# A change to a kernel

A Trainium2 kernel in raw Bass for eight cores. Each change is traced through the code before it is run; then its result is given, and at the end why.

## The inputs

From the reference program:

~~~python
kernel_name = 'mk_seq_preln_d1_jaxref_2048_b43df5'
~~~

The reference program's inputs, by name, type and shape, before any split over the cores:

~~~text
L0_attn_x: float32 [4, 4096, 2048]
L0_attn_Wq: float32 [2048, 2048]
L0_attn_bq: float32 [2048]
L0_attn_Wk: float32 [2048, 2048]
L0_attn_bk: float32 [2048]
L0_attn_Wv: float32 [2048, 2048]
L0_attn_bv: float32 [2048]
L0_attn_Wo: float32 [2048, 2048]
L0_attn_bo: float32 [2048]
L0_ffn_w_gate: float32 [8192, 2048]
L0_ffn_w_up: float32 [8192, 2048]
L0_ffn_w_down: float32 [2048, 8192]
~~~

## The kernel

This version passes the check below. Parts that the changes do not touch are left out, as marked.

~~~python
import numpy as np
from contextlib import ExitStack
import concourse.bass as bass
import concourse.mybir as mybir
from concourse.bass_utils import run_bass_kernel_spmd
F32 = mybir.dt.float32
BF16 = mybir.dt.bfloat16
FP8 = mybir.dt.float8e4
I32 = mybir.dt.int32
AF = mybir.ActivationFunctionType
ALU = mybir.AluOpType
AX = mybir.AxisListType
D = 2048
S = 4096
NH = 16
DH = 128
DF = 8192
OWN = 2048
NIC = D // 128
NW_OWN = OWN // 512
NW_KV = S // 512
NKB = S // 128
TWO_PI = 2.0 * np.pi
CH = float(np.round(TWO_PI * 2 ** 11) * 2.0 ** -11)
CM = float(np.round((TWO_PI - CH) * 2 ** 25) * 2.0 ** -25)
CL = float(np.round((TWO_PI - CH - CM) * 2 ** 39) * 2.0 ** -39)
CR = float(np.float32(TWO_PI - CH - CM - CL))
IH = float(np.float32(1.0 / TWO_PI))
IL = float(np.float32(1.0 / TWO_PI - IH))
PH = float(np.float32(np.pi / 2))
PM2 = float(np.float32(np.pi / 2 - PH))
PL2 = float(np.float32(np.pi / 2 - PH - PM2))
PIM = float(np.nextafter(np.float32(np.pi), np.float32(0.0)))
MAGIC = float(3 * 2 ** 51)
RND = float(3 * 2 ** 22)
SCALE = float(np.float32(1.0 / np.sqrt(128.0)))
class _RInst:
    __slots__ = ("incs",)
    def __init__(self):
        self.incs = []
    def then_inc(self, sem, val=1):
        self.incs.append((sem, val))
        return self
class Rec:
    FUSE = ("tensor_tensor", "tensor_scalar", "scalar_tensor_tensor", "tensor_copy",
            "tensor_reduce", "reciprocal", "memset", "activation")
    def __init__(self, name):
        self.name = name
        self.ops = []
        self.seen = {}
    def _op(self, meth, *a, **k):
        inst = _RInst()
        self.ops.append((meth, a, k, inst))
        return inst
    def __getattr__(self, meth):
        if meth.startswith("_") or meth in ("name", "ops", "seen", "replay"):
            raise AttributeError(meth)
        return lambda *a, **k: self._op(meth, *a, **k)
# ... lines 59 to 78 left out
    def __init__(self, h, name):
        self.h = h
        self.name = name
        self.v = 0
    def inc(self, inst, n=1):
        inst.then_inc(self.h, n)
        self.v += n
        return self.v
def build_program(upto=99):
    nc = bass.Bass("TRN2", target_bir_lowering=False)
    d_xkv = nc.dram_tensor("xkv", [S, D], F32, kind="ExternalInput")
    d_WqT = nc.dram_tensor("WqT", [D, D], F32, kind="ExternalInput")
    d_WkT = nc.dram_tensor("WkT", [D, D], F32, kind="ExternalInput")
    d_WvT = nc.dram_tensor("WvT", [D, D], F32, kind="ExternalInput")
    d_WoT = nc.dram_tensor("WoT", [D, D], F32, kind="ExternalInput")
    d_bqT = nc.dram_tensor("bqT", [128, NH], F32, kind="ExternalInput")
    d_bkT = nc.dram_tensor("bkT", [128, NH], F32, kind="ExternalInput")
    d_bqS = nc.dram_tensor("bqS", [128, NH], F32, kind="ExternalInput")
    d_bkS = nc.dram_tensor("bkS", [128, NH], F32, kind="ExternalInput")
    d_bvb = nc.dram_tensor("bvb", [128, D], F32, kind="ExternalInput")
    d_bob = nc.dram_tensor("bob", [128, D], F32, kind="ExternalInput")
    d_wgT = nc.dram_tensor("wgT", [D, DF], F32, kind="ExternalInput")
    d_wuT = nc.dram_tensor("wuT", [D, DF], F32, kind="ExternalInput")
    d_wdT = nc.dram_tensor("wdT", [DF, D], F32, kind="ExternalInput")
    d_qpos = nc.dram_tensor("qpos", [1, OWN], F32, kind="ExternalInput")
    d_pos = nc.dram_tensor("pos", [1, NKB + 128], F32, kind="ExternalInput")
    d_kpos = nc.dram_tensor("kpos", [128, NKB], F32, kind="ExternalInput")
    d_jcol = nc.dram_tensor("jcol", [128, 1], F32, kind="ExternalInput")
    d_sgn = nc.dram_tensor("sgn", [128, 1], F32, kind="ExternalInput")
    d_ident = nc.dram_tensor("ident", [128, 128], F32, kind="ExternalInput")
    d_out = nc.dram_tensor("out", [OWN, D], F32, kind="ExternalOutput")
    d_xlnkv = nc.dram_tensor("xlnkv", [S, D], BF16)
    d_qT = nc.dram_tensor("qTd", [D, OWN], BF16)
    d_kT = nc.dram_tensor("kTd", [D, S], BF16)
    d_v = nc.dram_tensor("vd", [NH, 128, NKB, 128], BF16)
    d_x1 = nc.dram_tensor("x1d", [OWN, D], F32)
    d_xint = nc.dram_tensor("xintd", [OWN, D], BF16)
    d_h = nc.dram_tensor("hd", [NW_OWN, DF // 512, 128, 2048], F32)
    d_w0 = nc.dram_tensor("w0d", [16, 128, 1024], FP8)
    d_wdt = nc.dram_tensor("wdtd", [4, 8, 128, 4096], FP8)
    Y = Rec("sync")
    T = Rec("tensor")
    V = Rec("vector")
    Sc = Rec("scalar")
    G = Rec("gpsimd")
    RECS = [Y, T, V, Sc, G]
    st = ExitStack()
    sems = []
    def mksem(name):
        s = Sem(st.enter_context(nc.semaphore(name)), name)
        sems.append(s)
        return s
    sT = mksem("sT")
    sV = mksem("sV")
    sS = mksem("sS")
    sG = mksem("sG")
    dm = {n: mksem("d_" + n) for n in
          ["misc", "x0", "x1", "xt0", "xt1", "w0", "st0", "st1", "q0", "q1",
           "kv0", "kv1", "c0", "c1", "h0", "h1", "o0", "o1", "p0", "p1",
           "g0", "g1", "u0", "u1", "dd0", "dd1", "wr0", "wr1", "wr2", "tn0",
           "tn1", "wa0", "wa1", "wb0", "wb1", "gx0", "gx1", "gs0", "gs1", "gi",
           "W0", "W1", "W2", "xl0", "xl1", "xl2", "ls0", "ls1", "bv", "bv1", "bv2", "kv2", "kv3", "tw", "ts", "wg0", "wg1", "wg2", "wg3", "l0", "l1", "l2", "hs0", "hs1", "hs2", "wd0", "wd1", "wd2", "wd3",
           "xi0", "xi1", "xi2", "xi3", "ob0", "ob1", "ob2", "ob3", "vs0", "vs1", "vs2", "vs3",
           "r0", "r1", "r2"] + [f"t{w}" for w in range(8)]}
    def wait(rec, *toks):
        for sem, val in toks:
            if val > rec.seen.get(sem.name, 0):
                rec.seen[sem.name] = val
                rec.wait_ge(sem.h, val)
    def barrier_all():
        for r in RECS:
            wait(r, *[(s, s.v) for s in sems])
    sb = lambda name, shape, dt: st.enter_context(nc.sbuf_tensor(name, shape, dt))
# ... lines 152 to 163 left out
    sbA = lambda name, shape, dt: pA.enter_context(nc.sbuf_tensor(name, shape, dt))
# ... lines 165 to 170 left out
    sb01 = lambda name, shape, dt: p01.enter_context(nc.sbuf_tensor(name, shape, dt))
    g_sel = sb01("g_sel", [128, 143], BF16)
# ... lines 173 to 183 left out
    big = [st.enter_context(nc.psum_tensor(f"big{i}", [128, 1024], F32)) for i in range(2)]
    pb = [big[i // 2][:, (i % 2) * 512:(i % 2 + 1) * 512] for i in range(4)]
    pb += [st.enter_context(nc.psum_tensor(f"pb{i}", [128, 512], F32))[:] for i in (4, 5)]
    prel = [(sT, 0)] * 8
    def vop(meth, *a, **k):
        wait(V, (sV, sV.v))
        return sV.inc(getattr(V, meth)(*a, **k))
    def sop(meth, *a, **k):
        wait(Sc, (sS, sS.v))
        return sS.inc(getattr(Sc, meth)(*a, **k))
    def gop(meth, *a, **k):
        wait(G, (sG, sG.v))
        return sG.inc(getattr(G, meth)(*a, **k))
    def top(meth, *a, **k):
        return sT.inc(getattr(T, meth)(*a, **k))
    gop("memset", g_ones_row[:], 1.0)
# ... lines 200 to 217 left out
    def kv_of(n):
        if n <= LAST3:
            b = (n % 3) * 6144
            return kvR[:, b:b + 3072], kvR[:, b + 3072:b + 6144], n % 3
        b = ((n - LAST3 - 1) % 2) * 8192
        return kvR[:, b:b + 4096], kvR[:, b + 4096:b + 8192], 3 + (n - LAST3 - 1) % 2
    def load_head(n):
# ... lines 225 to 236 left out
        W = 1024 * (t + 1)
# ... lines 238 to 243 left out
    with ExitStack() as p1:
        sb1 = lambda name, shape, dt: p1.enter_context(nc.sbuf_tensor(name, shape, dt))
        banks = pb + [p1.enter_context(nc.psum_tensor(f"p1b{i}", [128, 512], F32))[:]
# ... lines 247 to 252 left out
        vo = [sb1(f"p1_vo{i}", [128, 512], BF16)[:] for i in range(2)]
# ... lines 254 to 264 left out
        NEARLY = 28
        xslot = [b % 3 if b < NEARLY else b % 2 for b in range(NKB)]
        lslot = [b % 2 if b < NEARLY else 0 for b in range(NKB)]
        def x_load(b):
            xsem[xslot[b]].inc(Sc.dma_start(xb[xslot[b]], d_xkv.ap()[b * 128:(b + 1) * 128, :]),
                               16)
        def x_load_after(b):
            later = [c for c in range(b + 1, NKB) if xslot[c] == xslot[b]]
            if later:
                x_load(later[0])
# ... lines 275 to 282 left out
        def bv_load(g, *frees):
            wait(Y, *frees)
            bvsem[g].inc(Y.dma_start(bvbuf[g], d_bvb.ap()[:, g * 512:(g + 1) * 512]), 16)
            return (bvsem[g], bvsem[g].v)
# ... lines 287 to 290 left out
        KQ = [(k, g) for k in ("k", "q") for g in range(8)]
        WV = [W0f, W1f, W2f, W1f]
        WSRC = {"v": d_WvT, "k": d_WkT, "q": d_WqT}
# ... lines 294 to 299 left out
        def W_load(u, *frees):
            wait(G, *frees)
            cw = 512 if u[0] == "v" else 256
            for part in range(4):
                src = WSRC[u[0]].ap()[part * 512:(part + 1) * 512,
                                      u[1] * cw:(u[1] + 1) * cw].rearrange(
                    "(c p) o -> p c o", p=128)
                dst = wbuf[u][:, part * 4 * cw:(part + 1) * 4 * cw].rearrange(
                    "p (c o) -> p c o", c=4)
                wsm[u].inc(G.dma_start(dst, src), 16)
            wtok[u] = (wsm[u], wsm[u].v)
# ... lines 311 to 316 left out
        wait(T, (sV, sV.v), memtok)
        top("matmul", banks[7][:, 0:1], g_ones_row[:], g_c127[:], start=True, stop=True)
        wait(T, misctok)
        top("matmul", banks[6][:, 0:128], g_ones_row[:], qposr, start=True, stop=True)
        wait(V, (sT, sT.v), misctok)
        vop("tensor_copy", g_rec127[:], banks[7][:, 0:1])
# ... lines 323 to 331 left out
        def ln_stats(b):
            sl = xslot[b]
            st3 = lnS[:, (b % 3) * 32:(b % 3 + 1) * 32]
            wait(V, (xsem[sl], xsem[sl].v))
            for i in range(4):
                sV.inc(V.bn_stats(st3[:, i * 6:(i + 1) * 6], xb[sl][:, i * 512:(i + 1) * 512]))
            vop("bn_aggr", st3[:, 24:26], st3[:, 0:24])
            vop("tensor_scalar", st3[:, 26:27], st3[:, 25:26], 1e-5, None, ALU.add)
            wait(Sc, (sV, sV.v))
            sop("activation", st3[:, 27:28], st3[:, 26:27], AF.Ln)
            sop("activation", st3[:, 28:29], st3[:, 27:28], AF.Exp, bias=0.0, scale=-0.5)
            return (sS, sS.v)
        def ln_norm(b, rtok):
            sl = xslot[b]
            so = lslot[b]
            st3 = lnS[:, (b % 3) * 32:(b % 3 + 1) * 32]
            wait(V, rtok)
            vop("scalar_tensor_tensor", st3[:, 29:30], st3[:, 24:25], -1.0, st3[:, 28:29],
                ALU.mult, ALU.mult)
# ... lines 351 to 359 left out
        def turn(b):
            so = lslot[b]
            x3 = xT[b // 4][:].rearrange("p (c t) -> p c t", c=NIC)
            toks = []
            wait(T, lntok[b], identtok)
            for half in range(2):
# ... lines 366 to 373 left out
                if half == 0:
                    wait(Sc, (sT, sT.v), *x7free[b // 4])
                    sS.inc(Sc.activation(dst, src, AF.Identity))
                    toks.append((sS, sS.v))
                else:
                    wait(V, (sT, sT.v), *x7free[b // 4])
                    sV.inc(V.tensor_copy(dst, src))
                    toks.append((sV, sV.v))
                tfree[half] = toks[-1]
            lfree[so] = (sT, sT.v)
            xttok[b] = toks
        x7free = {w: [] for w in range(NW_KV)}
        vsem = [dm["vs0"], dm["vs1"], dm["vs2"], dm["vs3"]]
        vfree = [None] * 4
        nbank = [0]
        nvo = [0]
        vlast = {}
        def v_unit(b, g):
# ... lines 392 to 395 left out
            wait(T, wtok[("v", g)], *xttok[b], bankfree[bk])
            for ic in range(NIC):
                m = T.matmul(banks[bk], xT[w][:, ic * 512 + (b % 4) * 128:
                                              ic * 512 + (b % 4 + 1) * 128],
                             wb[:, ic * 512:(ic + 1) * 512],
                             start=(ic == 0), stop=(ic == NIC - 1))
            sT.inc(m)
            vlast[g] = (sT, sT.v)
            e = nvo[0] % (4 if g < 2 else 2)
            nvo[0] += 1
            wait(V, (sT, sT.v), bvtok[g])
            if vfree[e]:
                wait(V, vfree[e])
            sV.inc(V.tensor_tensor(vo[e], banks[bk], bvbuf[g], ALU.add))
            bankfree[bk] = (sV, sV.v)
            wait(Y, (sV, sV.v))
            vsem[e].inc(Y.dma_start(
                d_v.ap()[g * 4:(g + 1) * 4, :, b, :].rearrange("h p d -> p h d"),
                vo[e].rearrange("p (h d) -> p h d", h=4)), 16)
            vfree[e] = (vsem[e], vsem[e].v)
        for b in range(NKB + 2):
            if b < NKB:
# ... lines 418 to 438 left out
        for mi, (wd, Rr, Cc) in enumerate([(d_wgT, D, DF), (d_wuT, D, DF)]):
            for ti in range(Rr // 128):
                for c in range(Cc // 1024):
                    items.append((mi, wd.ap()[ti * 128:(ti + 1) * 128, c * 1024:(c + 1) * 1024]))
        wsem = [dm["wb0"], dm["wb1"]]
        wfree = [(sV, sV.v)] * 2
        wi = [0]
        wpend = []
        def wa_load():
            k = wi[0]
            if k >= len(items):
                return
            wi[0] += 1
            sl = k % 2
            wait(Y, wfree[sl])
            wsem[sl].inc(Y.dma_start(wat[sl], items[k][1]), 16)
            wpend.append((k, (wsem[sl], wsem[sl].v)))
        def wa_reduce():
            if not wpend:
# ... lines 458 to 477 left out
        def wa_step():
            wa_reduce()
# ... lines 480 to 489 left out
        NT = NKB + 128
        def tables():
# ... lines 492 to 500 left out
            wait(T, tok, bankfree[bk], postok)
            top("matmul", banks[bk][:, 0:1], g_ones_row[:], tsm[0:1, 1:2], start=True, stop=True)
            top("matmul", banks[bk][:, 128:128 + NT], g_ones_row[:], posr, start=True,
                stop=True)
            wait(Sc, (sT, sT.v))
# ... lines 506 to 553 left out
        def table_block(b, which):
            sinP, cosP = ttab[:, NKB:NT], ttab[:, NT + NKB:2 * NT]
            tab, c0 = (Ctab, 0) if which == 0 else (Stab, 64)
            out = tab[:, b * 128:(b + 1) * 128]
            vop("tensor_scalar", out, cosP, tbase[:, c0 + b:c0 + b + 1], None, ALU.mult)
            vop("scalar_tensor_tensor", out, sinP, tbase[:, c0 + 32 + b:c0 + 33 + b], out,
                ALU.mult, ALU.add)
        bvtok[2] = bv_load(2, vfree[2], vfree[3])
        tsteps, tdone, tabq = tables(), [], list(range(NKB))
        for g in (2, 3):
# ... lines 564 to 566 left out
            for b in range(NKB):
                v_unit(b, g)
                wa_step()
                if g == 2:
                    if not tdone and next(tsteps, 1):
                        tdone.append(1)
                    for _ in range(2 if tdone else 0):
                        if tabq:
                            table_block(tabq.pop(0), 0)
                else:
                    table_block(b, 1)
            while g == 2 and tabq:
                table_block(tabq.pop(0), 0)
        vend = (sV, sV.v)
        qs = [W1f[:, i * 512:(i + 1) * 512] for i in range(2)]
        t1 = [W1f[:, 1024 + i * 512:1536 + i * 512] for i in range(2)]
        t2 = W1f[:, 2048:2560]
        ro = [W1f[:, 2560 + i * 256:2816 + i * 256].bitcast(BF16) for i in range(3)]
        sq = [W1f[:, 3328 + i * 256:3584 + i * 256].bitcast(BF16) for i in range(3)]
        ones128 = bvt[:, 256:384]
        nmk, nmq = bvt[:, 0:128], bvt[:, 128:256]
        vop("memset", bvt[:, 0:256], 0.0)
        vop("memset", ones128, 1.0)
        identf = bvt[:, 384:512]
        wait(V, identtok)
        vop("tensor_copy", identf, g_ident[:])
        nmtok = (sV, sV.v)
        pN = banks[7]
        pNfree = [(sV, sV.v)]
        qsfree = [(sV, sV.v)] * 2
        rofree = [[(sV, sV.v)]] * 3
        sqfree = [(sV, sV.v)] * 3
        rsem = [dm["r0"], dm["r1"], dm["r2"]]
        ropeq = []
        sqq = []
        normq = []
        wait(Sc, vend)
        def rope_tail():
            i, kind, h, w, nw, qtok, bk = ropeq.pop(0)
            e, e3 = i % 2, i % 3
            bT, bs = (g_bkT, g_bkS) if kind == "k" else (g_bqT, g_bqS)
            c0 = w * 512 if kind == "k" else w * 1024
            wait(V, qtok)
            sV.inc(V.scalar_tensor_tensor(t1[e], banks[bk], bT[:, h:h + 1],
                                          Ctab[:, c0:c0 + 512], ALU.add, ALU.mult))
            bankfree[bk] = (sV, sV.v)
            vop("scalar_tensor_tensor", t2, qs[e], bs[:, h:h + 1], Stab[:, c0:c0 + 512],
                ALU.add, ALU.mult)
            qsfree[e] = (sV, sV.v)
            wait(V, *rofree[e3])
            vop("tensor_tensor", ro[e3], t1[e], t2, ALU.add)
            rtok = (sV, sV.v)
            wait(Y, rtok)
            dst = d_kT if kind == "k" else d_qT
            rsem[e3].inc(Y.dma_start(
                dst.ap()[h * 128:(h + 1) * 128, w * 512:(w + 1) * 512], ro[e3]), 16)
            sqq.append((i, kind, h, w, nw, rtok, (rsem[e3], rsem[e3].v)))
        def square():
            i, kind, h, w, nw, rtok, dtok = sqq.pop(0)
            e3 = i % 3
            wait(Sc, rtok, sqfree[e3])
            sS.inc(Sc.activation(sq[e3], ro[e3], AF.Square))
            rofree[e3] = [dtok, (sS, sS.v)]
            normq.append((i, kind, h, w, nw, (sS, sS.v)))
        def norm():
            i, kind, h, w, nw, stok = normq.pop(0)
            e3 = i % 3
            wait(T, stok)
            if w == 0:
                wait(T, pNfree[0])
            top("matmul", pN, g_sel[:, 15 - w:143 - w], sq[e3],
                start=(w == 0), stop=(w == nw - 1))
            sqfree[e3] = (sT, sT.v)
            if w == nw - 1:
                wait(V, (sT, sT.v))
                nm = nmk if kind == "k" else nmq
                vop("tensor_reduce", nm[0:16, h:h + 1], pN[0:16, :], AX.X, ALU.max)
                pNfree[0] = (sV, sV.v)
        i = 0
        wlast = {}
        wait(V, vlast[3])
        wait(Sc, vlast[3])
        for gi, u in enumerate(KQ):
            kind, g = u
            wb = wbuf[u]
            nw = NW_KV if kind == "k" else NW_OWN
            if gi + 1 < len(KQ):
                W_load(KQ[gi + 1], vend if gi == 0 else wlast[gi - 1])
            if gi == 10:
                stored = [(s, s.v) for s in rsem + vsem]
            if gi == 12:
                wait(Y, wlast[7], *stored)
                for n in range(3):
                    load_head(n)
            for hh in range(2):
                h = g * 2 + hh
                for w in range(nw):
                    xw = w if kind == "k" else 2 * w
                    bk = nbank[0] % 7
                    nbank[0] += 1
                    wait(T, wtok[u], bankfree[bk])
                    for ic in range(NIC):
                        m = T.matmul(banks[bk], wb[:, ic * 256 + hh * 128:
                                                   ic * 256 + (hh + 1) * 128],
                                     xT[xw][:, ic * 512:(ic + 1) * 512],
                                     start=(ic == 0), stop=(ic == NIC - 1))
                    sT.inc(m)
                    mtok = (sT, sT.v)
                    e = i % 2
                    wait(Sc, mtok, qsfree[e])
                    sS.inc(Sc.activation(qs[e][0:64, :], banks[bk][64:128, :], AF.Identity))
                    sS.inc(Sc.activation(qs[e][64:128, :], banks[bk][0:64, :], AF.Identity))
                    qtok = (sS, sS.v)
                    ropeq.append((i, kind, h, w, nw, qtok, bk))
                    if len(ropeq) > 1:
                        rope_tail()
                    if len(sqq) > 1:
                        square()
                    if len(normq) > 1:
                        norm()
                    wa_step()
                    i += 1
            wlast[gi] = (sT, sT.v)
        while ropeq:
            rope_tail()
        while sqq:
            square()
        while normq:
            norm()
        while wpend:
            wa_reduce()
        wait(T, (sV, sV.v), *[bankfree[b] for b in (3, 4)])
        for j, nm in enumerate((nmk, nmq)):
            sT.inc(T.transpose(banks[3 + j][:, 0:128], nm, identf))
            wait(V, (sT, sT.v))
            vop("tensor_reduce", g_nB[0:16, j:j + 1], banks[3 + j][0:16, 0:16], AX.X, ALU.max)
        wait(Sc, (sV, sV.v))
        sop("activation", g_nB[0:16, 0:2], g_nB[0:16, 0:2], AF.Ln)
        wait(V, (sS, sS.v))
        vop("tensor_tensor", g_nB[0:16, 2:3], g_nB[0:16, 0:1], g_nB[0:16, 1:2], ALU.add)
        wait(Sc, (sV, sV.v))
        sop("activation", g_nB[0:16, 3:4], g_nB[0:16, 2:3], AF.Exp, bias=0.0, scale=0.5)
        wait(V, (sS, sS.v))
        vop("tensor_scalar", g_Bd[0:16, :], g_ident[0:16, 0:16], g_nB[0:16, 3:4], -SCALE,
            ALU.mult, ALU.mult)
        wait(T, (sV, sV.v), bankfree[5])
        top("matmul", banks[5][:, 0:NH], ones128, g_Bd[:], start=True, stop=True)
        wait(V, (sT, sT.v))
        vop("tensor_copy", g_negB[:], banks[5][:, 0:NH])
# ... lines 716 to 719 left out
    NTB = OWN // 128
    with ExitStack() as p2:
        p2l = ExitStack()
        p2r = ExitStack()
        sb2 = lambda name, shape, dt: p2l.enter_context(nc.sbuf_tensor(name, shape, dt))
        sb3 = lambda name, shape, dt: p2r.enter_context(
            nc.sbuf_tensor(name, shape, dt, side="right"))
        sbk = lambda name, shape, dt: p2.enter_context(
            nc.sbuf_tensor(name, shape, dt, side="right"))
        pb67 = [st.enter_context(nc.psum_tensor(f"p2b{i}", [128, 512], F32)) for i in (6, 7)]
# ... lines 730 to 738 left out
        xres = [sb3(f"p2_xr{i}", [128, D], F32) for i in range(2)]
        Wosb = sb3("p2_Wo", [128, NIC * D], BF16)
        ctxT1 = sb3("p2_ctxT1", [128, NH * 512], BF16)
        ctxT = [ctxT0, ctxT1]
        NEB = 4
        LAG = 3
# ... lines 745 to 747 left out
        two = sb2("p2_two", [128, 1024], FP8)
        wsem = dm["w0"]
        wopart = [0]
        def wo_load(parts):
            for _ in range(parts):
                if wopart[0] < 16:
                    part = wopart[0]
                    wopart[0] += 1
                    wsem.inc(G.dma_start(Wosb[:, part * D:(part + 1) * D],
                                         d_WoT.ap()[part * 128:(part + 1) * 128, :]), 16)
        dm["misc"].inc(Y.dma_start(g_bob[:], d_bob.ap()), 16)
        bobtok = (dm["misc"], dm["misc"].v)
        def pairs_of(t):
            diag = [(8 * t + j, 8 * t + 4 + j, j * 128) for j in range(4)]
            full = [(2 * i, 2 * i + 1, None) for i in range(4 * t)]
            return [p for i in range(4) for p in (diag[i:i + 1] + full[i:i + 1])] + full[4:]
# ... lines 764 to 775 left out
        xifree = []
        xistored = {}
        lndone = []
        xrtok = {}
# ... lines 780 to 788 left out
            def add_bo():
                if tb not in xrtok:
                    wait(G, tok, bobtok)
                    xrtok[tb] = (sG, gop("tensor_tensor", xres[sl][:], xres[sl][:], g_bob[:],
                                         ALU.add))
            return add_bo
        def ln2(tb):
# ... lines 796 to 800 left out
            def store_x1():
                wait(G, (sV, sV.v))
                x1sem[sl].inc(G.dma_start(d_x1.ap()[tb * 128:(tb + 1) * 128, :], x1[:]), 16)
            def stats(i):
                def f():
                    if i == 0:
                        store_x1()
                    vop("bn_stats", bst[:, i * 6:(i + 1) * 6], x1[:, i * 512:(i + 1) * 512])
                return f
            def aggr():
                vop("bn_aggr", bag[sl][:], bst[:])
                vop("tensor_scalar", rs[sl][:], var, 1e-5, None, ALU.add)
                wait(Sc, (sV, sV.v))
                sop("activation", rs[sl][:], rs[sl][:], AF.Ln)
                sop("activation", rs[sl][:], rs[sl][:], AF.Exp, bias=0.0, scale=-0.5)
            def fmax():
                vop("tensor_reduce", mx, x1[:], AX.X, ALU.max)
            def fmin():
                vop("tensor_reduce", mn, x1[:], AX.X, ALU.min)
            def cols():
                vop("tensor_tensor", a, mx, mean, ALU.subtract)
                vop("tensor_tensor", b, mean, mn, ALU.subtract)
                vop("tensor_tensor", a, a, b, ALU.max)
                wait(V, (sS, sS.v))
                vop("tensor_tensor", a, a, rs[sl][:], ALU.mult)
                vop("tensor_scalar", a, a, 1e-5, None, ALU.max)
                vop("tensor_scalar", g_sxinv[:, tb:tb + 1], a, g_rec127[:], None, ALU.mult)
                vop("reciprocal", b, g_sxinv[:, tb:tb + 1])
                vop("tensor_tensor", s6, rs[sl][:], b, ALU.mult)
                vop("tensor_tensor", s7, mean, s6, ALU.mult)
                vop("tensor_scalar", s7, s7, -1.0, None, ALU.mult)
            def scale():
                if tb < 12:
                    wait(V, (x1sem[sl], x1sem[sl].v))
                    vop("tensor_scalar", x1[:], x1[:], s6, s7, ALU.mult, ALU.add)
                else:
                    wait(Sc, (x1sem[sl], x1sem[sl].v), (sV, sV.v))
                    sop("activation", x1[:], x1[:], AF.Identity, bias=s7, scale=s6)
            def rnd():
                wait(V, *xifree, *([(sS, sS.v)] if tb >= 12 else []))
                vop("tensor_scalar", xib[:], x1[:], RND, -RND, ALU.add, ALU.add)
                x1free[sl] = [(sV, sV.v)]
                wait(G, (sV, sV.v))
                xisem.inc(G.dma_start(d_xint.ap()[tb * 128:(tb + 1) * 128, :], xib[:]), 16)
                xifree[:] = [(xisem, xisem.v)]
                xistored[tb] = (xisem, xisem.v)
            return [stats(0), stats(1), stats(2), stats(3), aggr, fmax, fmin, cols, scale, rnd,
                    lambda: lndone.append(tb)]
        def wo_group(w, g, bank):
            tbl, dmc = g // 4, g % 4
            tb = w * 4 + tbl
            def mm(c):
                def f():
                    if c == NH - 1:
                        wait(T, ctxdone[(w, NH - 1)])
                    if c == 0:
                        wait(T, (wsem, wsem.v), ctxdone[(w, NH - 2)])
                        if bank in wofree:
                            wait(T, wofree[bank])
                    m = T.matmul(WOB[bank],
                                 ctxT[w % 2][:, c * 512 + tbl * 128:c * 512 + (tbl + 1) * 128],
                                 Wosb[:, c * D + dmc * 512:c * D + (dmc + 1) * 512],
                                 start=(c == 0), stop=(c == NH - 1))
                    if c == NH - 1:
                        sT.inc(m)
                        if g == 15:
                            ctxTfree[w % 2] = (sT, sT.v)
                        evac()
                return f
            def evac():
                while dmc == 0 and tb >= 2 and tb - 2 not in lndone:
                    vq.pop(0)()
                if tb not in xrtok:
                    pend.pop(tb)()
                wait(V, (sT, sT.v), xrtok[tb], *(x1free[tb % 2] if dmc == 0 else []))
                vop("tensor_tensor", x1b[tb % 2][:, dmc * 512:(dmc + 1) * 512], WOB[bank],
                    xres[tb % 2][:, dmc * 512:(dmc + 1) * 512], ALU.add)
                wofree[bank] = (sV, sV.v)
                if dmc == 3:
                    xrfree[tb % 2] = (sV, sV.v)
                    vq.extend(ln2(tb))
                    nxt = xr_load(tb + 2)
                    if nxt:
                        pend[tb + 2] = nxt
                        vq.append(nxt)
            return [mm(c) for c in range(NH)]
        WOB = {0: psum_o[:], 1: pb[0], 2: pb[1], 3: pb[2], 4: pb[3]}
# ... lines 888 to 891 left out
        def groups_at(t, h):
            if t == 1:
                return 0 if h < 4 else 1 + (h % 3 == 0)
            return 0 if h == 0 else 1 + (h == NH - 1)
        steps = []
        for n, (t, h) in enumerate(heads):
            pl = pairs_of(t)
            for i, pr in enumerate(pl):
                steps.append((n, t, h, i, len(pl), pr))
        done = []
        epi = []
        def consume(g):
# ... lines 904 to 924 left out
            if i == np_ - 1:
                hdone[n] = (sT, sT.v)
                epi.append((n, t, h, (sT, sT.v)))
        def epilogue():
            n, t, h, tok = epi.pop(0)
# ... lines 930 to 950 left out
        def tern0(j, step):
# ... lines 952 to 963 left out
            else:
# ... lines 965 to 969 left out
                wait(G, (sV, sV.v))
                dm["ts"].inc(G.dma_start(d_w0.ap()[j], two[:]), 16)
                tstok[0] = (dm["ts"], dm["ts"].v)
        for g in range(len(steps) + LAG):
            if g < len(steps):
                n, t, h, i, np_, (ka, kb, c0) = steps[g]
                if t == NW_OWN - 1 and 1 <= h <= 8 and i % 8 in (0, 4, 6):
# ... lines 977 to 982 left out
                if i == 0:
                    fillrate = -(-4 * len(fillq) // (3 * np_))
                bank = big[g % 2]
                wait(T, scfree[g % 2])
# ... lines 987 to 1003 left out
                if c0 is not None:
# ... lines 1005 to 1008 left out
                    etok = (sV, sV.v)
                done.append(etok)
                for _ in range(fillrate):
                    if fillq:
# ... lines 1013 to 1020 left out
            if MEAN0 <= g < MEAN0 + 16:
# ... lines 1022 to 1027 left out
                elif hop == 3:
                    wait(T, mtok)
                    top("matmul", psum_o[0:1, 0:1], col, g_ones_col[:], start=True, stop=True)
                    wait(V, (sT, sT.v))
                    vop("tensor_scalar", tot, psum_o[0:1, 0:1], 1.0 / (D * DF), 1e-5, ALU.mult,
                        ALU.max)
                    mtok = (sV, sV.v)
                elif hop == 6:
                    wait(T, mtok)
                    top("matmul", psum_o[:, 0:1], g_ones_row[:], tot, start=True, stop=True)
                    wait(V, (sT, sT.v))
                    for t_s, f in zip(wstats[mi], (-1.0, 0.5, -0.5)):
                        vop("tensor_scalar", t_s[:], psum_o[:, 0:1], f, None, ALU.mult)
                    wofree[0] = (sV, sV.v)
            if vq and (g >= len(steps) or steps[g][5][2] is None):
                vq.pop(0)()
        wofree.update({b: scfree[0] for b in (1, 2)})
        wofree.update({b: scfree[1] for b in (3, 4)})
        attn = [(s, s.v) for s in (sT, sS, sV)] + [tstok[0]]
        p2l.close()
        pA.close()
        NFW = DF // 512
        NTOK = OWN // 128
        pbx = pb + [p[:] for p in pb67]
        p4 = st.enter_context(ExitStack())
        sb4 = lambda name, shape, dt: p4.enter_context(nc.sbuf_tensor(name, shape, dt))
        ones128 = sb4("p4_ones", [128, 128], F32)
        identf = sb4("p4_identf", [128, 128], F32)
        diag = [sb4(f"p4_diag{i}", [128, 128], F32) for i in range(4)]
        hacc = sb4("p4_hacc", [128, OWN], F32)
        colg = sb4("p4_colg", [128, NTOK], F32)
        colu = sb4("p4_colu", [128, NTOK], F32)
        p4f = ExitStack()
        sbf = lambda name, shape, dt: p4f.enter_context(nc.sbuf_tensor(name, shape, dt))
        wg0 = sbf("p4_wg0", [128, 2 * NIC * 512], FP8)
        wgt, wut = [wg0[:, 0:8192]], [wg0[:, 8192:16384]]
        xiT = [sbf(f"p4_xiT{w}", [128, NIC * 512], BF16) for w in range(2)]
        Cg = sbf("p4_Cg", [128, OWN], F32)
        for e in (Y, G, V, Sc):
            wait(e, *attn)
        for j in range(16):
            ob = (wgt, wut)[j % 2][0]
            dm["dd1"].inc(Y.dma_start(ob[:, (j // 2) * 1024:(j // 2 + 1) * 1024], d_w0.ap()[j]),
                          16)
        w0tok = (dm["dd1"], dm["dd1"].v)
        gop("memset", ones128[:], 1.0)
        gop("memset", hacc[:], 0.0)
        hacctok = (sG, sG.v)
        vop("tensor_copy", identf[:], g_ident[:])
        xts = [dm["xt1"], dm["h0"], dm["x0"], dm["x1"]]
        xtok = {}
        def xi_load(w):
            wait(Y, xistored[4 * w + 3])
            for ic in range(NIC):
                xts[w].inc(Y.dma_start(
                    xiT[w][:, ic * 512:(ic + 1) * 512],
                    d_xint.ap()[w * 512:(w + 1) * 512, ic * 128:(ic + 1) * 128],
                    transpose=True), 16)
            xtok[w] = (xts[w], xts[w].v)
        def row_prep(col):
            for b in range(4):
                vop("tensor_scalar", diag[b][:], identf[:], col[:, b:b + 1], None, ALU.mult)
            return (sV, sV.v)
        def row_mm(bank, *free):
            wait(T, hacctok, *free)
            for b in range(4):
                m = T.matmul(pbx[bank][:, b * 128:(b + 1) * 128], ones128[:], diag[b][:],
                             start=True, stop=True)
            sT.inc(m)
        def gate_row(w, bank):
            wait(V, (sT, sT.v))
            vop("tensor_copy", Cg[:, w * 512:(w + 1) * 512], pbx[bank][:])
        def gate_cols(w):
            c = slice(w * 4, w * 4 + 4)
            vop("tensor_scalar", colg[:, c], g_sxinv[:, c], swn_g[:], None, ALU.mult)
            vop("tensor_scalar", colu[:, c], g_sxinv[:, c], swn_u[:], None, ALU.mult)
            return row_prep(colg[:, c])
        rowfree = [ctxfree[0], ctxfree[1]]
        xi_load(0)
        xi_load(1)
        for g in range(16):
            if g % 4 == 0 and g < 12:
                dtok = gate_cols(g // 4)
            for f in wo_group(3, g, g % 5):
                f()
            if g % 4 == 2 and g < 12:
                row_mm(4 + (g // 4) % 2, dtok, rowfree[(g // 4) % 2])
            if g % 4 == 3 and g < 12:
                gate_row(g // 4, 4 + (g // 4) % 2)
                rowfree[(g // 4) % 2] = (sV, sV.v)
            for _ in range(3):
                if vq:
                    vq.pop(0)()
        wodone = [(sT, sT.v), (sV, sV.v), (sS, sS.v)] + [(xs, xs.v) for xs in xsem]
        p2r.close()
        sbr = lambda name, shape, dt: p2r.enter_context(
            nc.sbuf_tensor(name, shape, dt, side="right"))
        if True:
            xiT += [sbr(f"p4_xiT{w}", [128, NIC * 512], BF16) for w in (2, 3)]
            wfb = [sbr(f"p4_wf{i}", [128, 2048], F32) for i in range(3)]
            wpb = sbr("p4_wp", [128, 2048], BF16)
            wg1 = sbr("p4_wg1", [128, 2 * NIC * 512], FP8)
            wgt.append(wg1[:, 0:8192])
            wut.append(wg1[:, 8192:16384])
            wdb = [sbr(f"p4_wdb{i}", [128, 2048], FP8) for i in range(2)]
            hb = [sbr(f"p4_hb{i}", [128, 512], F32) for i in range(3)]
            tgb = [sbr(f"p4_tg{i}", [128, 512], F32) for i in range(2)]
            abb = [sbr(f"p4_ab{i}", [128, 512], F32) for i in range(2)]
            for e in (Y, G, V, Sc):
                wait(e, *wodone)
            xi_load(2)
            sgb = [sbr(f"p4_sg{i}", [128, 512], F32) for i in range(2)]
            wlsem = [dm["tn0"], dm["tn1"], dm["wr0"]]
# ... lines 1141 to 1144 left out
            def w_load(src, k):
                sl = k % 3
                if wlfree[sl]:
                    wait(Y, wlfree[sl])
                wlsem[sl].inc(Y.dma_start(wfb[sl][:].rearrange("p (c o) -> p c o", c=src.shape[1])
                                          if len(src.shape) == 3 else wfb[sl][:], src), 16)
                return (wlsem[sl], wlsem[sl].v)
            def tern_a(k, ltok, tau):
                wait(V, ltok, (sV, sV.v))
                vop("tensor_scalar", wpb[:], wfb[k % 3][:], tau[:], None, ALU.is_gt)
            def tern_b(k, out, ntau, free):
                if free:
                    wait(V, free)
                vop("scalar_tensor_tensor", out, wfb[k % 3][:], ntau[:], wpb[:],
                    ALU.is_lt, ALU.subtract, saturate=False)
                wlfree[k % 3] = (sV, sV.v)
            def stripe_jobs(fw):
                slf = fw % 2
                jobs = []
                for grp in range(4):
                    for wT, ob, tau, ntau in [(d_wgT, wgt[slf], tau_g, ntau_g),
                                              (d_wuT, wut[slf], tau_u, ntau_u)]:
                        src = wT.ap()[grp * 512:(grp + 1) * 512,
                                      fw * 512:(fw + 1) * 512].rearrange(
                            "(c p) o -> p c o", p=128)
                        jobs.append((src, ob[:, grp * 2048:(grp + 1) * 2048], tau, ntau,
                                     None))
                return jobs
            def down_jobs(fw):
                jobs = []
                for ti in range((fw - 7) * 8, (fw - 6) * 8) if 7 <= fw < 15 else ():
                    jobs.append((d_wdT.ap()[ti * 128:(ti + 1) * 128, :], wdb[ti % 2][:],
                                 tau_d, ntau_d, ti))
                return jobs
# ... lines 1179 to 1187 left out
            def mean_load():
                k = wmn[0]
                if k < DF // 128:
                    wmn[0] += 1
                    if wmfree[k % 2]:
                        wait(G, wmfree[k % 2])
                    wmsem[k % 2].inc(G.dma_start(wmb[k % 2][:],
                                                 d_wdT.ap()[k * 128:(k + 1) * 128, :]), 16)
                    wmq.append((k, (wmsem[k % 2], wmsem[k % 2].v)))
            def mean_sum():
                if wmq:
                    k, tok = wmq.pop(0)
                    wait(Sc, tok)
                    sS.inc(Sc.activation(wmb[k % 2][:], wmb[k % 2][:], AF.Abs,
                                         accum_out=wmcol[:, k:k + 1]))
                    wmfree[k % 2] = (sS, sS.v)
                    mean_load()
            def mean_down(bank, free):
                wait(V, wmfree[0], wmfree[1])
                vop("tensor_reduce", wmean[:, 0:1], wmcol[:], AX.X, ALU.add)
                wait(T, (sV, sV.v), free)
                top("matmul", pbx[bank][:, 0:1], ones128[:], wmean[:, 0:1], start=True,
                    stop=True)
                wait(V, (sT, sT.v))
                vop("tensor_scalar", wmean[:, 1:2], pbx[bank][:, 0:1], 1.0 / (D * DF), 1e-5,
                    ALU.mult, ALU.max)
                vop("tensor_scalar", swn_d[:], wmean[:, 1:2], -1.0, None, ALU.mult)
                vop("tensor_scalar", tau_d[:], wmean[:, 1:2], 0.5, None, ALU.mult)
                vop("tensor_scalar", ntau_d[:], wmean[:, 1:2], -0.5, None, ALU.mult)
            queue = []
            loaded = []
            def feed_load():
                if queue:
                    k = job[0]
                    job[0] += 1
                    j = queue.pop(0)
                    loaded.append((k, j, w_load(j[0], k)))
            stripefree = [None, None]
            def tern_first():
                k, (src, out, tau, ntau, ti), ltok = loaded[0]
                tern_a(k, ltok, tau)
# ... lines 1229 to 1244 left out
            sttok = {}
            sttok[0] = w0tok
            last15 = []
            w3 = 0
# ... lines 1249 to 1257 left out
            def row_max():
                e, w, tok = late.pop(0)
                ha = hacc[:, w * 512:(w + 1) * 512]
                wait(V, tok, accfree[w])
                sV.inc(V.tensor_tensor(ha, ha, abb[e][:], ALU.max))
                abfree[e] = accfree[w] = (sV, sV.v)
# ... lines 1264 to 1270 left out
            QG = [(w, g) for w in range(NW_OWN) for g in range(16)]
            ql = []
            nq = [0]
            def hq_of(w, g):
                return hqt[(w * 4 + g // 4) % 6][:, (g % 4) * 2048:(g % 4 + 1) * 2048]
            def q_load():
                k = len(ql)
                if k < len(QG):
                    sl = k % 3
                    if lfree[sl]:
                        wait(G, lfree[sl])
                    wait(G, *htoks[QG[k]])
                    lsem[sl].inc(G.dma_start(wfb[sl][:], d_h.ap()[QG[k][0], QG[k][1]]), 16)
                    ql.append((lsem[sl], lsem[sl].v))
            def q_do(*frees):
                k = nq[0]
                nq[0] += 1
                w, g = QG[k]
                sl = k % 3
                wait(V, ql[k])
                hv = wfb[sl][:].rearrange("p (a t) -> p a t", a=4)
                fb = Fb[:, w * 512:(w + 1) * 512].unsqueeze(1).broadcast_to([128, 4, 512])
                vop("tensor_tensor", hv, hv, fb, ALU.mult)
                wait(V, *frees)
                vop("tensor_scalar", hq_of(w, g), wfb[sl][:], RND, -RND, ALU.add, ALU.add)
                lfree[sl] = qtok[(w, g)] = (sV, sV.v)
# ... lines 1297 to 1316 left out
            def h_row(w, bank, dtok, free):
                row_mm(bank, dtok, free)
                wait(V, (sT, sT.v))
                vop("tensor_copy", Fb[:, w * 512:(w + 1) * 512], pbx[bank][:])
                return (sV, sV.v)
# ... lines 1322 to 1326 left out
            def wd_load():
                k = len(wl)
                if k < len(wq):
                    w, dmc, c = wq[k]
                    sl = k % 4
                    if wdfree2[sl]:
                        wait(Y, wdfree2[sl])
                    wdsem[sl].inc(Y.dma_start(wds[sl], d_wdt.ap()[dmc, c]), 16)
                    wl.append((wdsem[sl], wdsem[sl].v))
            for fw in range(NFW):
                slf = fw % 2
                if fw + 1 < NFW:
                    queue += stripe_jobs(fw + 1)
                queue += down_jobs(fw)
                while queue and len(loaded) < 3:
                    feed_load()
                units = [(fs, w) for fs in range(4) for w in range(NW_OWN)]
                if fw in (0, NFW - 1):
                    units.sort(key=lambda u: u[1])
                if True:
                    for u, (fs, w) in enumerate(units):
# ... lines 1348 to 1363 left out
                        while vq and i < 12:
                            vq.pop(0)()
                            if len(vq) % 3 == 0:
                                break
                        if fw == 0 and w3 is not None and not vq:
                            if w3 == 0:
                                xi_load(3)
                                dtok = gate_cols(3)
                            elif w3 == 3:
# ... lines 1373 to 1380 left out
                        wait(T, xtok[w], sttok[fw], bankfree[bg])
                        for ic in range(NIC):
                            mm = T.matmul(pbx[bg][:],
                                          wgt[slf][:, ic * 512 + fs * 128:
                                                   ic * 512 + (fs + 1) * 128],
                                          xiT[w][:, ic * 512:(ic + 1) * 512],
                                          start=(ic == 0), stop=(ic == NIC - 1))
                        gtok = (sT, sT.inc(mm))
                        wait(T, bankfree[bu])
                        for ic in range(NIC):
                            mm = T.matmul(pbx[bu][:],
                                          wut[slf][:, ic * 512 + fs * 128:
                                                   ic * 512 + (fs + 1) * 128],
                                          xiT[w][:, ic * 512:(ic + 1) * 512],
# ... lines 1395 to 1515 left out
def _finalize(nc, st, RECS):
    with nc.Block() as block:
        block.sync(lambda e: RECS[0].replay(e))
        block.tensor(lambda e: RECS[1].replay(e))
        block.vector(lambda e: RECS[2].replay(e))
        block.scalar(lambda e: RECS[3].replay(e))
        block.gpsimd(lambda e: RECS[4].replay(e))
    st.close()
    return nc
def build(upto=99):
    nc, st, RECS = build_program(upto)
    return _finalize(nc, st, RECS)
def own_index(par):
    return np.concatenate([np.arange(128 * g, 128 * (g + 1)) for g in range(par, NKB, 2)])
def kv_index(par):
    blocks = []
    for t in range(NW_OWN):
        for q in (par, 1 - par):
            blocks += [8 * t + 2 * j + q for j in range(4)]
    return np.concatenate([np.arange(128 * g, 128 * (g + 1)) for g in blocks])
def host_inputs(inputs):
# ... lines 1537 to 1564 left out
    jcol = np.tile(np.arange(64, dtype=np.float32), 2).reshape(128, 1)
# ... lines 1566 to 1582 left out
def kernel(**inputs):
    in_maps = host_inputs(inputs)
    nc = build()
    res = run_bass_kernel_spmd(nc, in_maps, core_ids=list(range(8)))
    out = np.empty((4, S, D), np.float32)
    for c in range(8):
        b, par = c // 2, c % 2
        out[b, own_index(par)] = np.asarray(res.results[c]["out"])
    return out
~~~

## The check

Each version is built for the chip and then run in the instruction-level simulator with its race detector on. The run must end, and the outputs must be finite and agree with the reference within bounds. A version can fail by a data race, a semaphore race, a deadlock, NaN or inf, wrong values, a read of memory that it has not written, or a refusal by the build. The simulator fills memory that was never written with NaN and refuses most reads of bytes that still belong to an earlier tile.

## Change 1, to the kernel above

~~~diff
--- before.py
+++ after.py
@@ -595,7 +595,8 @@
         pNfree = [(sV, sV.v)]
         qsfree = [(sV, sV.v)] * 2
         rofree = [[(sV, sV.v)]] * 3
-        sqfree = [(sV, sV.v)] * 3
+        sq.append(vo[0])
+        sqfree = [(sV, sV.v)] * 3 + [vfree[0]]
         rsem = [dm["r0"], dm["r1"], dm["r2"]]
         ropeq = []
         sqq = []
@@ -623,20 +624,20 @@
             sqq.append((i, kind, h, w, nw, rtok, (rsem[e3], rsem[e3].v)))
         def square():
             i, kind, h, w, nw, rtok, dtok = sqq.pop(0)
-            e3 = i % 3
-            wait(Sc, rtok, sqfree[e3])
-            sS.inc(Sc.activation(sq[e3], ro[e3], AF.Square))
+            e3, e4 = i % 3, i % 4
+            wait(Sc, rtok, sqfree[e4])
+            sS.inc(Sc.activation(sq[e4], ro[e3], AF.Square))
             rofree[e3] = [dtok, (sS, sS.v)]
             normq.append((i, kind, h, w, nw, (sS, sS.v)))
         def norm():
             i, kind, h, w, nw, stok = normq.pop(0)
-            e3 = i % 3
+            e4 = i % 4
             wait(T, stok)
             if w == 0:
                 wait(T, pNfree[0])
-            top("matmul", pN, g_sel[:, 15 - w:143 - w], sq[e3],
+            top("matmul", pN, g_sel[:, 15 - w:143 - w], sq[e4],
                 start=(w == 0), stop=(w == nw - 1))
-            sqfree[e3] = (sT, sT.v)
+            sqfree[e4] = (sT, sT.v)
             if w == nw - 1:
                 wait(V, (sT, sT.v))
                 nm = nmk if kind == "k" else nmq
@@ -682,7 +683,7 @@
                         rope_tail()
                     if len(sqq) > 1:
                         square()
-                    if len(normq) > 1:
+                    if len(normq) > 2:
                         norm()
                     wa_step()
                     i += 1
@@ -1076,10 +1077,10 @@
         vop("tensor_copy", identf[:], g_ident[:])
         xts = [dm["xt1"], dm["h0"], dm["x0"], dm["x1"]]
         xtok = {}
-        def xi_load(w):
-            wait(Y, xistored[4 * w + 3])
-            for ic in range(NIC):
-                xts[w].inc(Y.dma_start(
+        def xi_load(w, q=Y, part=range(NIC)):
+            wait(q, xistored[4 * w + 3])
+            for ic in part:
+                xts[w].inc(q.dma_start(
                     xiT[w][:, ic * 512:(ic + 1) * 512],
                     d_xint.ap()[w * 512:(w + 1) * 512, ic * 128:(ic + 1) * 128],
                     transpose=True), 16)
@@ -1104,12 +1105,12 @@
             return row_prep(colg[:, c])
         rowfree = [ctxfree[0], ctxfree[1]]
         xi_load(0)
-        xi_load(1)
         for g in range(16):
             if g % 4 == 0 and g < 12:
                 dtok = gate_cols(g // 4)
             for f in wo_group(3, g, g % 5):
                 f()
+            xi_load(1, Sc, [g])
             if g % 4 == 2 and g < 12:
                 row_mm(4 + (g // 4) % 2, dtok, rowfree[(g // 4) % 2])
             if g % 4 == 3 and g < 12:
~~~

### Trace

1. The hunks, in order.
- H1: `sq` gains a fourth entry `vo[0]` (SBUF, bf16, [128,512]); `sqfree` gains `vfree[0]`, a token on `vsem[0]`.
- H2: `square()` writes `sq[i % 4]` on ScalarE and waits `sqfree[e4]`; `ro` and `rofree` stay mod 3.
- H3: `norm()` reads `sq[i % 4]` on TensorE into `pN = banks[7]` and sets `sqfree[e4]`.
- H4: `norm()` runs at `len(normq) > 2`, one unit later.
- H5: `xi_load` takes a queue `q` and a chunk list `part`; wait and DMA go to `q`.
- H6: `xi_load(1)` on SP is removed; `xi_load(1, Sc, [g])` is issued on ACT once per `g` in 0..15. It touches `xiT[1]`, `d_xint`, `xts[1] = dm["h0"]`, `xtok[1]`.

2. H1, legality and earlier users of `vo[0]`. It is `sb1(f"p1_vo{i}", [128, 512], BF16)[:]`, the same shape and dtype as the bitcast `sq` entries (256 fp32 = 512 bf16). It is legal as an ACT output and as a matmul moving operand, and no new space is taken. Its last writer is `V.tensor_tensor(vo[e], ...)` in `v_unit`, and its last reader is the store on `vsem[e]`. Can the first Square overwrite it while that store reads? `vfree[0] = (vsem[0], vsem[0].v)` is taken after the last `v_unit`. For g = 2, 3 the slot is `nvo % 2`, so slot 0 is used and the token is not None. At i = 3, `wait(Sc, rtok, sqfree[3])` holds ACT until the store completes, and the store itself followed `wait(Y, (sV, sV.v))`. That chain closes both hazards. Lines 254 to 264, where `vo` may be extended, are left out.

3. H2 to H4, the steady loop by hand. At unit j: `rope_tail(j-1)` from j = 1, `square(j-2)` from j = 2 onward once `sqq` holds two. In detail, j=1 gives sqq=[0]; j=2 gives sqq=[0,1], so square(0) and normq=[0]; j=3 square(1); j=4 square(2), normq=[0,1,2], so norm(0). Hence unit j traces square(j-2), then norm(j-4). Is the reader of a slot traced before its next writer? square(4) writes slot 0 at j=6, and norm(0) was traced at j=4, so `sqfree[0]` holds its `sT` token. In the middle, square(101) at j=103 writes slot 1, last read by norm(97) at j=101. Four slots cover the lag with one to spare.

4. The drain. Units total 8·2·8 + 8·2·4 = 192, i = 0..191. After j=191, squares to 189 and norms to 187 are traced: sqq=[190], ropeq=[191], normq=[188,189]. Then rope_tail(191), square(190) into slot 2 (previous reader norm(186), traced), square(191) into slot 3 (previous reader norm(187), traced). Norms 188..191 read slots 0..3, four distinct buffers. No pending value is overwritten.

5. `pN` and cycles. Norms still pop in order, so `start=(w == 0)` and `wait(T, pNfree[0])` pair as before, with the reduce of the previous head traced ahead. Every wait names a token already traced, so no cycle can form. `ro` reuse is unchanged: rope_tail(j-1) needs `rofree` from square(j-4), traced at j-2. Bank 7 lies outside `nbank % 7`.

6. H5 and H6, the DRAM read. Window 1 covers `d_xint` rows 512..1023, token blocks 4..7. `wait(Sc, xistored[7])` is on the single `xisem`, and each `rnd()` waits `xifree` on V before writing `xib`, so the stores are serial and the count for block 7 covers 4..6. The same key was looked up at an earlier trace point before, so it exists. The ACT queue is HWDGE, which the transpose needs.

7. The SBUF write. `xiT[1]` is fresh memory released by `p2l`/`pA`; `for e in (Y, G, V, Sc): wait(e, *attn)` already includes Sc before the first new DMA. Chunks g = 0..15 write disjoint columns `g*512`. `xtok[1]` is rewritten each call and ends at 16·16 above its base, the full count; the reader's `wait(T, xtok[w], ...)` is traced after the loop. No wait on `dm["h0"]` at a partial count is printed.

8. Neighbours on ACT. In the loop Sc otherwise runs only `vq` work from `ln2` (`aggr`, and `scale` for tb ≥ 12). The new wait depends on a store from window 1, long traced, so it blocks nothing circularly. The removed `xi_load(1)` carried `wait(Y, xistored[7])`; the next SP load waits `xistored[11]`, a higher count.

9. Two transposing streams. `xi_load(0)` issues 16 DMAs with `transpose=True` on SP, incrementing `dm["xt1"]`. The first `xi_load(1, Sc, [0])` issues a transpose on ACT. What holds it? Only `attn` and `xistored[7]`. Nothing on Sc waits `xtok[0]`, and no chain through T or V does either, since T first waits `xtok[0]` in the gate loop. At g=0 Sc has no traced wait behind `wo_group`, so it issues at once, while SP first pushes 16 `d_w0` loads and then its 16 transposes. The Trainium skill, DMA: Bandwidth & Descriptors, states that transposes issued from SP and from ACT form two streams, that in flight together they can silently corrupt both destinations, and that the later stream must wait for the earlier one's full completion count. That wait is missing.

10. The same at the other end. `xi_load(2)` on SP waits `wodone` (sT, sV, sS, `xsem`) and `xistored[11]`. `sS` counts ACT engine instructions, not completion of DMAs issued from its queue, and `dm["h0"]` is not in the list unless the unseen `xsem` definition holds it. The last ACT transposes and SP's window 2 are likewise unordered by any printed line.

11. How does this show in the check? The bytes of the two streams are disjoint (`xiT[0]`, `xiT[1]`, reads only of `d_xint`), so it is not a same-address conflict. It is an unordered pair on the shared crossbar, which the Trainium skill, Debugging Trainium Hangs, calls corruption and not a hang. How the simulator or builder reports it the Trainium skill does not say. The missing order is a static property on every schedule, so an ordering check reports it as a race; a refusal at build or a byte-only check that lets it through are the alternatives.

12. Weighing. The `sq` ring is sound: `vo[0]` is closed by `vfree[0]`, the lag by four slots. The one fault is the ACT transposes of window 1 unordered against SP's transposes of window 0, met first, and again against window 2. The forecast is that the race detector flags this unordered pair; a pass is possible only if concurrent transposes go unmodelled.

Verdict before the run: it fails with a data race (chance of passing: 35 in 100).

### Result

The version failed with a data race.

~~~text
RaceCondition: Serialization hazard (transpose DMA then transpose DMA): the earlier instruction completes at semaphore $118 >= 80 and engine SP has only waited for $118 >= 0 when the current instruction issues; two descriptor streams (different issuing engines or SWDGE queues) may have crossbar transposes in flight at the same time. On trn2 both complete with status ok while whole source rows can land in the wrong columns of both destinations. Make that engine wait for the value the earlier instruction completes at, its full completion count: a smaller count, or waiting only until the earlier instruction has issued, is not enough.
Earlier instruction:
I-36105 : ACT DmaTransposeAnt out=[dt.bfloat16@p4_xiT1_set+2048:[[8192, 128], [1, 512]]] in=[dt.bfloat16@xintd_set+1049088:[[2048, 512], [1, 128]]] tile_src_rows=16 tile_src_cols=128  update:S[d_h0]+=16
Current instruction:
I-1516 :  SP DmaTransposeAnt out=[dt.bfloat16@p4_xiT0_set:[[8192, 128], [1, 512]]] in=[dt.bfloat16@xintd_set:[[2048, 512], [1, 128]]] tile_src_rows=16 tile_src_cols=128  update:S[d_xt1]+=16
~~~

## Trying a fix

Steps 9 and 10 found it. The message pairs ACT's chunk 4 of `xiT[1]` (`d_h0` 80 = 5 * 16) with SP's chunk 0 of `xiT[0]`; ACT had overtaken SP. Each change of queue in `xi_load` needs the previous window's full count: ACT on `xtok[0]`, SP on `xtok[1]`.

~~~diff
--- before.py
+++ after.py
@@ -1080,4 +1080,6 @@
         def xi_load(w, q=Y, part=range(NIC)):
             wait(q, xistored[4 * w + 3])
+            if w in (1, 2):
+                wait(q, xtok[w - 1])
             for ic in part:
                 xts[w].inc(q.dma_start(
~~~

ACT now issues no transpose before all 16 of window 0 have landed, and SP starts window 2 only after all 16 of window 1; window 3 stays on SP's stream. Both tokens are traced before their waits, so no cycle arises. ACT's `ln2` work may be held behind SP, which needs nothing later from ACT. What remains is a hazard that the first message hid, such as an unprinted line's order on the reused memory. Chance of passing: 85 in 100.

The patched version passed the check.

The run confirms that both queue changes in `xi_load` satisfy the detector; the patched version was not run on a chip. The patch cures the fault. It gives up overlap between window 1's transposes and those of windows 0 and 2. No run tested either wait alone, so the need for the `xtok[1]` wait is not proven by a run. "which needs nothing later from ACT" holds only up to SP's window 0; its window 2 waits `wodone` and `xtok[1]`.

## Why change 1 failed

The rule comes from the message and agrees with the Trainium skill, DMA: Bandwidth & Descriptors: the later of two transposing streams must wait for the earlier one's full completion count. Before the change the printed `xi_load` issued each of its transposes through `Y`, one stream, so these lines needed no such wait. On the chip the results could be wrong too: the skill page reports, as measured, silent corruption of both destinations.

The trace in hindsight. Step 9 decided it. Step 9 sought the missing wait on ACT; the message names the same two streams the other way round, with SP as the engine that lacks the wait. The result settles step 11's doubt: the detector models concurrent transpose streams and reports a race. Step 10's pair with `xi_load(2)` was not reached in the failing run; it rested on the left-out `xsem` definition, and the patched version orders it. Step 2 rested in part on left-out `vo` lines, step 7 on printed uses of `dm["h0"]` only. The patched version keeps the four-slot `sq` ring, so steps 2 to 5 hold in the simulator.

To carry over. When a transposing DMA is moved to another queue, list the transposes on every other queue before and after it, gathers with transpose from GpSimd included. Check that the later of any two such streams waits for the earlier one's full completion count, even where their bytes are disjoint.
